# A change to a kernel

A Trainium2 kernel in raw Bass. Each change is traced through the code before it is run; then its result is given, and at the end why.

## The inputs

From the reference program:

~~~python
kernel_name = 'mk_xattn_ffn_d2_seqx_r8_83f753'
~~~

The reference program's inputs, by name, type and shape:

~~~text
x: float32 [8, 128, 512]
ctx_4096: float32 [8, 128, 512]
L0_xattn_Wq: float32 [512, 512]
L0_xattn_bq: float32 [512]
L0_xattn_Wk: float32 [512, 128]
L0_xattn_bk: float32 [128]
L0_xattn_Wv: float32 [512, 128]
L0_xattn_bv: float32 [128]
L0_xattn_Wo: float32 [512, 512]
L0_xattn_bo: float32 [512]
L0_ffn_gate_w: float32 [16, 512]
L0_ffn_bias: float32 [16]
L0_ffn_Wg: float32 [16, 256, 512]
L0_ffn_Wu: float32 [16, 256, 512]
L0_ffn_Wd: float32 [16, 512, 256]
L0_ffn_Sg: float32 [256, 512]
L0_ffn_Su: float32 [256, 512]
L0_ffn_Sd: float32 [512, 256]
L1_xattn_Wq: float32 [512, 4096]
L1_xattn_Wk: float32 [512, 512]
L1_xattn_Wv: float32 [512, 512]
L1_xattn_Wo: float32 [4096, 512]
L1_ffn_weight: float32 [512, 512]
L1_ffn_lora_A: float32 [8, 512, 16]
L1_ffn_lora_B: float32 [8, 16, 512]
L1_ffn_gw1: float32 [32, 512]
L1_ffn_gb1: float32 [32]
L1_ffn_ln_gamma: float32 [32]
L1_ffn_ln_beta: float32 [32]
L1_ffn_gw2: float32 [8, 32]
L1_ffn_gb2: float32 [8]
~~~

## The kernel

This version passes the check below. Parts that the changes do not touch are left out, as marked.

~~~python
from contextlib import ExitStack
import concourse.bass as bass
from concourse import mybir
F32 = mybir.dt.float32
F32R = mybir.dt.float32r
U32 = mybir.dt.uint32
ALU = mybir.AluOpType
ACT = mybir.ActivationFunctionType
AX = mybir.AxisListType
P = 128
B = 8
D = 512
KT = D // P
HB = B // 2
HT = HB * P
LN_EPS = 1e-5
H0, KV0, HD0 = 32, 8, 16
G0 = H0 // KV0
E0, TOP0, I0 = 16, 4, 256
IT = I0 // P
H1, KV1 = 32, 4
UH = 4
UNITS = H1 // UH
SCALE0 = 0.25
SCALE1 = float(P) ** -0.5
E1, TOP1, R1 = 8, 2, 16
# ... lines 27 to 34 stand in the diff
    def wait(self, *tokens):
        for t in tokens:
            if t is None:
                continue
            sem, value = t
            if self.seen.get(sem.name, 0) < value:
                self.eng.wait_ge(sem, value)
                self.seen[sem.name] = value
    def did(self, ins):
        self.count += 1
        ins.then_inc(self.sem, 1)
        return (self.sem, self.count)
    def last(self):
        return (self.sem, self.count)
class Ring:
    def __init__(self, bufs):
        self.bufs, self.reader, self.at = bufs, [None] * len(bufs), 0
    def take(self):
        i = self.at % len(self.bufs)
        self.at += 1
        return i, self.bufs[i], self.reader[i]
    def release(self, i, token):
        self.reader[i] = token
class Landing(Ring):
    def __init__(self, bufs, sems):
        super().__init__(bufs)
        self.sems, self.fills = sems, [0] * len(bufs)
    def filled(self, i, ins):
        self.fills[i] += 1
        ins.then_inc(self.sems[i], 16)
        return (self.sems[i], 16 * self.fills[i])
def three(hi_lo_a, hi_lo_b):
    (ah, al), (bh, bl) = hi_lo_a, hi_lo_b
    return (ah, bh), (ah, bl), (al, bh)
def layers_kernel(nc, A, out):
    with ExitStack() as whole:
        scope = [whole]
        def sb(name, shape, dt=F32):
            return scope[-1].enter_context(nc.sbuf_tensor(name, shape, dt))
        def pair(name, shape):
            return sb(name + "_hi", shape, F32R), sb(name + "_lo", shape, F32R)
        def sem(name):
            return whole.enter_context(nc.semaphore(name))
        pe = Queue(nc.tensor, sem("pe_done"))
        act = Queue(nc.scalar, sem("act_done"))
        dve = Queue(nc.vector, sem("dve_done"))
        pool = Queue(nc.gpsimd, sem("pool_done"))
        sp = Queue(nc.sync, sem("sp_unused"))
        def load(dst, src, sem_):
            nc.sync.dma_start(dst, src).then_inc(sem_, 16)
            return (sem_, 16)
        def loaded(name, dst, src):
            return load(dst, src, sem("ld_" + name))
        def split(hi, lo, src, ready, free=None, hi_on=None):
            if hi_on is pool:
                pool.wait(*ready, free)
                t = pool.did(nc.gpsimd.tensor_copy(hi, src))
            else:
                act.wait(*ready, free)
                t = act.did(nc.scalar.activation(hi, src, ACT.Copy))
            dve.wait(t, *ready, free)
            return dve.did(nc.vector.tensor_tensor(lo, src, hi.bitcast(F32), ALU.subtract))
        def mm_group(dst, pairs, mark=True):
            pairs = list(pairs)
            for n, (a, b) in enumerate(pairs):
                ins = nc.tensor.matmul(dst, a, b, start=(n == 0), stop=(n == len(pairs) - 1))
            return pe.did(ins) if mark else None
# ... lines 102 to 105 left out
        bank = [whole.enter_context(nc.psum_tensor(f"bank{i}", [P, 512], F32)) for i in range(8)]
        x = sb("x", [P, B, D])
        x_ready = [None] * B
        xnA = pair("xnA", [P, KT, HT])
        consts = sb("consts", [P, CONST])
        ident = consts[:, C_ID:C_ID + P]
# ... lines 112 to 119 left out
        t_const = loaded("consts", consts[:, :], A["consts"])
        s_x = [sem(f"ld_x{b}") for b in range(B)]
        def layer_norm(tiles, dest, banks, dest_free=None):
            b0 = tiles[0]
            for b in tiles:
                dve.wait(x_ready[b])
# ... lines 126 to 128 left out
            act.wait(t, t_const)
            r = rstd[:, b0:b0 + len(tiles)]
            t = act.did(nc.scalar.activation(r, moments[:, b0:b0 + len(tiles), 1], ACT.Sqrt, bias=eps))
            dve.wait(t)
            t_r = dve.did(nc.vector.reciprocal(r, r))
            for n, b in enumerate(tiles):
                i, buf, free = xn_ring.take()
                dve.wait(t_r, free)
                t = dve.did(nc.vector.tensor_scalar(buf[:, :], x[:, b, :], moments[:, b, 0:1],
                                                    rstd[:, b:b + 1], ALU.subtract, ALU.mult))
                j, ps, ps_free = banks.take()
                pe.wait(t, t_const, ps_free)
                for k in range(KT):
                    ins = nc.tensor.transpose(ps[:, k * P:(k + 1) * P], buf[:, k * P:(k + 1) * P], ident)
                t = pe.did(ins)
                xn_ring.release(i, t)
                cols = slice((b % HB) * P, (b % HB + 1) * P)
                ps3 = ps[:, :].rearrange("p (k t) -> p k t", k=KT)
                t = split(dest[0][:, :, cols], dest[1][:, :, cols], ps3, [t], dest_free)
                banks.release(j, t)
            return t
        with ExitStack() as phase:
            scope.append(phase)
            ctxT = pair("ctx0", [P, KT, HT])
            w_raw = sb("w0_raw", [P, KT, D])
            wq = pair("wq0", [P, KT, D])
            wkv = pair("wkv0", [P, 2, KT, P])
            wo = pair("wo0", [P, KT, D])
# ... lines 157 to 184 stand in the diff
            t_bk = loaded("bk0", bk[:, :], A["bk0"])
            t_bv = loaded("bv0", bv[:, :], A["bv0"].broadcast_to([P, P]))
            t_bo = loaded("bo0", bo[:, :], A["bo0"].broadcast_to([P, D]))
            for b in range(HB, B):
                x_ready[b] = load(x[:, b, :], A["x"][b], s_x[b])
            t_zero = []
            for hi, lo in vp:
                for half_ in (hi, lo):
                    t_zero.append(pool.did(nc.gpsimd.memset(half_[:, :, :].bitcast(F32), 0.0)))
# ... lines 194 to 202 stand in the diff
            sp.wait(t_w["q"])
# ... lines 204 to 221 stand in the diff
                j, ps, free = banks.take()
                pe.wait(free, t_c, t_w["kv"])
                t = mm_group(ps[:, :], [q for k in range(KT) for q in three(
                    (wkv[0][:, 0, k, :], wkv[1][:, 0, k, :]), (ctxT[0][:, k, :], ctxT[1][:, k, :]))])
                act.wait(t, t_bk, kT_free)
                t = act.did(nc.scalar.activation(kT[0][:, :], ps[:, :], ACT.Identity, bias=bk[:, 0:1]))
                dve.wait(t)
                t_k = dve.did(nc.vector.scalar_tensor_tensor(
                    out=kT[1][:, :], in0=ps[:, :], scalar=bk[:, 0:1], in1=kT[0][:, :].bitcast(F32),
                    op0=ALU.add, op1=ALU.subtract))
                banks.release(j, t_k)
                j, ps, free = banks.take()
                pe.wait(free)
                for b in range(HB):
                    t = mm_group(ps[:, b * P:(b + 1) * P], [q for k in range(KT) for q in three(
                        (ctxT[0][:, k, b * P:(b + 1) * P], ctxT[1][:, k, b * P:(b + 1) * P]),
                        (wkv[0][:, 1, k, :], wkv[1][:, 1, k, :]))])
                ctx_free = t
                dve.wait(t, t_bv, v_free)
                t_v = dve.did(nc.vector.tensor_tensor(
                    v[:, :, :], ps[:, :].rearrange("p (b c) -> p b c", b=HB),
                    bv[:, :].unsqueeze(1).broadcast_to([P, HB, P]), ALU.add))
                banks.release(j, t_v)
                for m in range(KT):
                    j, ps, free = banks.take()
                    pe.wait(free, t_xn, t_w["q"])
                    t = mm_group(ps[:, :], [q for k in range(KT) for q in three(
                        (wq[0][:, k, m * P:(m + 1) * P], wq[1][:, k, m * P:(m + 1) * P]),
                        (xnA[0][:, k, :], xnA[1][:, k, :]))])
                    xn_free = t
                    act.wait(t, t_bq, qT_free)
                    t = act.did(nc.scalar.activation(qT[0][:, m, :], ps[:, :], ACT.Identity, bias=bq[:, m:m + 1]))
                    dve.wait(t)
                    t_q = dve.did(nc.vector.scalar_tensor_tensor(
# ... lines 256 to 407 stand in the diff
            scope.append(phase)
            xnB = pair("xnB", [P, KT, HT])
            xnT = [xnA, xnB]
            CH = 512
            raw = [sb(f"wf_raw{i}", [P, 3, 2, CH]) for i in range(2)]
            wf = [pair(f"wf{i}", [P, 3, 2, CH]) for i in range(2)]
            s_act = [sb(f"silu{i}", [P, HT]) for i in range(2)]
            z = [sb(f"z{i}", [P, HT]) for i in range(2)]
            zs = [pair(f"zs{i}", [P, IT, HT]) for i in range(2)]
            gate_raw = sb("gate_raw", [P, KT, E0])
            gate = pair("gate", [P, KT, E0])
            gbias = sb("gbias", [P, E0])
            sc = sb("sc", [P, B, E0])
            mx = sb("mxf", [P, B, 8])
            mi_ = sb("mif", [P, B, 8], U32)
            mif = sb("mifl", [P, B, TOP0])
            oh = sb("ohf", [P, B, TOP0, E0])
            cw = sb("cw", [P, B, E0])
            ssum = sb("ssum", [P, B])
            land = Landing(raw, [sem(f"ld_wf{i}") for i in range(2)])
            wf_ring = Ring(wf)
            up = Ring(bank[0:4])
            down = Ring(bank[4:8])
            s_ring, z_ring, zs_ring = Ring(s_act), Ring(z), Ring(zs)
            experts = list(range(E0 + 1))
            fetched, ready, chunks = {}, {}, []
            def fetch(e):
                i, buf, free = land.take()
                sp.wait(free)
                fetched[e] = (i, buf, land.filled(i, nc.sync.dma_start(
                    buf[:, :, :, :], A["wffn"][e])))
            def queue_split(e):
                i, buf, t_in = fetched[e]
                j, dst, free = wf_ring.take()
                ready[e] = [j, dst, None]
                def piece(a, c):
                    def go():
                        t = split(dst[0][:, a, c, :], dst[1][:, a, c, :], buf[:, a, c, :], [t_in], free)
                        ready[e][2] = t
                        if (a, c) == (2, 1):
                            land.release(i, t)
                            if e + 2 <= E0:
                                fetch(e + 2)
                    return go
                chunks.extend((e, piece(a, c)) for a in range(3) for c in range(2))
# ... lines 453 to 463 left out
            def hidden(e, h):
                j, w, t_w_ = ready[e]
                zj, zbuf, zfree = zs_ring.take()
                for it in range(IT):
# ... lines 468 to 477 left out
                    sj, sbuf, sfree = s_ring.take()
# ... lines 479 to 489 left out
            def output(e, h, zj, zbuf, t_z):
                j, w, t_w_ = ready[e]
                for b in range(HB):
# ... lines 493 to 498 left out
                    dve.wait(t, x_ready[tile])
# ... lines 500 to 511 left out
            def top(src, mx_, idx, idxf, onehot, k, n_exp, t):
# ... lines 513 to 516 left out
                for b in range(B):
                    t = dve.did(nc.vector.max_index(idx[:, b, :], mx_[:, b, :], src[:, b, :]))
                dve.wait(t)
                t = dve.did(nc.vector.tensor_copy(idxf[:, :, :], idx[:, :, 0:k]))
                dve.wait(t, t_const)
# ... lines 522 to 524 left out
            gj, gps, free = down.take()
            pe.wait(free, t_g, t_xn[1])
            for b in range(B):
                h, cols = b // HB, slice((b % HB) * P, (b % HB + 1) * P)
                t = mm_group(gps[:, b * E0:(b + 1) * E0], [q for k in range(KT) for q in three(
                    (xnT[h][0][:, k, cols], xnT[h][1][:, k, cols]), (gate[0][:, k, :], gate[1][:, k, :]))])
            act.wait(t)
            t = act.did(nc.scalar.activation(sc[:, :, :], gps[:, 0:B * E0].rearrange("p (b e) -> p b e", b=B),
# ... lines 533 to 535 left out
            t = dve.did(nc.vector.tensor_tensor(
                sc[:, :, :], sc[:, :, :], gbias[:, :].unsqueeze(1).broadcast_to([P, B, E0]), ALU.add))
            t = top(sc, mx, mi_, mif, oh, TOP0, E0, t)
            dve.wait(t)
            t = dve.did(nc.vector.tensor_reduce(cw[:, :, :], oh[:, :, :, :].rearrange("p b k e -> p b e k"),
                                                AX.X, ALU.add))
            dve.wait(t)
            t = dve.did(nc.vector.tensor_tensor(cw[:, :, :], cw[:, :, :], sc[:, :, :], ALU.mult))
            t2 = dve.did(nc.vector.tensor_reduce(ssum[:, :], mx[:, :, 0:TOP0], AX.X, ALU.add))
            dve.wait(t2)
            t2 = dve.did(nc.vector.tensor_scalar(ssum[:, :], ssum[:, :], 1e-20, None, ALU.add))
            dve.wait(t2)
            t2 = dve.did(nc.vector.reciprocal(ssum[:, :], ssum[:, :]))
            dve.wait(t2)
            t_cw = dve.did(nc.vector.tensor_tensor(
                cw[:, :, :], cw[:, :, :], ssum[:, :].unsqueeze(2).broadcast_to([P, B, E0]), ALU.mult))
            before = None
            for e in experts:
                if e + 1 <= E0:
                    queue_split(e + 1)
                for h in range(2):
                    z_ = hidden(e, h)
                    if before:
                        output(*before)
                    before = (e, h, *z_)
                    if h == 0:
                        background(3)
                    else:
                        background(6)
            output(*before)
            fence()
            scope.pop()
        with ExitStack() as phase:
            scope.append(phase)
            kT = pair("k1T", [P, KV1, 2, HT])
            v = pair("v1", [P, 2, HB, D])
            head = [pair(f"w1q{i}", [P, KT, P]) for i in range(4)]
            outw = [pair(f"w1o{i}", [P, D]) for i in range(2 * UH)]
            raw = [sb(f"w1_raw{i}", [P, D]) for i in range(2)]
            qT = [pair(f"q1T{i}", [P, UH, HT]) for i in range(2)]
            pr = [sb(f"p1_{i}", [P, UH, 2 * P]) for i in range(2)]
            pT = pair("p1T", [P, 2, UH * P])
            aT = pair("a1T", [P, UH * P])
            mx = [sb(f"mx1_{i}", [P, 4 * UH]) for i in range(2)]
            land = Landing(raw, [sem(f"ld_w1{i}") for i in range(2)])
            head_ring, out_ring = Ring(head), Ring(outw)
            s_ring = Ring(bank[0:4])
            t_ring = Ring(bank[4:6])
            o_ring, y_ring = Ring(bank[6:7]), Ring(bank[7:8])
            pr_ring = Ring(pr)
            q_free = [None, None]
            pT_free = [None, None]
            aT_free = None
            xn_free = None
# ... lines 590 to 597 left out
            for half in range(2):
# ... lines 599 to 608 left out
            def fetch():
                if loads:
                    name, n, ring = loads.pop(0)
                    i, buf, free = land.take()
                    sp.wait(free)
                    t = land.filled(i, nc.sync.dma_start(buf[:, :], A[name][n]))
                    splits.append((ring, i, buf, t))
            def weight():
                if not splits:
                    return
                ring, i, buf, t_in = splits.pop(0)
                j, dst, free = ring.take()
# ... lines 621 to 630 left out
            def project(w, t_w_, src, t_src, dst, dst_free):
                sj, ps, free = s_ring.take()
# ... lines 633 to 638 left out
            s_ctx = [sem(f"ld_ctx1{i}") for i in range(2)]
            n_ctx = [0, 0]
            for half in range(2):
                ctxT = qT[1]
                for k in range(KT):
                    xj, xbuf, xfree = xn_ring.take()
                    sp.wait(xfree)
                    nc.sync.dma_start(xbuf[:, :], A["ctxT"][half][:, k, :]).then_inc(s_ctx[xj], 16)
                    n_ctx[xj] += 16
                    t_c = split(ctxT[0][:, k, :], ctxT[1][:, k, :], xbuf[:, :], [(s_ctx[xj], n_ctx[xj])], q_free[1])
# ... lines 649 to 653 left out
                for g in range(KV1):
                    _, t_kc = project(wk[g][1], wk[g][2], ctxT, [t_c],
# ... lines 656 to 660 left out
                def value_tiles(part, src, t_src):
                    for b in range(HB):
                        cols = slice(b * P, (b + 1) * P)
                        sj, ps, free = s_ring.take()
# ... lines 665 to 670 left out
                t_cfree, _ = value_tiles(0, ctxT, [t_c])
# ... lines 672 to 680 left out
                steps = [(u, b) for u in range(UNITS) for b in range(HB)]
                state, t_qs = {}, {}
                def query(u, h):
                    nonlocal xn_free
                    j, w, t_w_ = have["head"].pop(0)
                    dst = qT[u % 2]
                    t, t2 = project(w, t_w_, xnA, [t_xn], (dst[0][:, h, :], dst[1][:, h, :]), q_free[u % 2])
                    head_ring.release(j, t)
                    xn_free = t
                    t_qs[u] = t2
                def scores(i):
                    u, b = steps[i]
                    g = u * UH // (H1 // KV1)
                    tok = slice(b * P, (b + 1) * P)
                    q = qT[u % 2]
                    st = state[i] = {"s": []}
                    for pr_ in range(UH // 2):
                        sj, ps, free = s_ring.take()
# ... lines 699 to 707 left out
                def softmax_max(i):
                    st = state[i]
                    j, _, free = pr_ring.take()
# ... lines 711 to 717 left out
                    st["nb"] = dve.did(nc.vector.tensor_scalar(m[:, UH:2 * UH], m[:, 0:UH], -SCALE1, None, ALU.mult))
                def softmax_exp(i):
# ... lines 720 to 722 left out
                    act.wait(st["nb"], st["free"])
                    for n, (sj, ps, _) in enumerate(st["s"]):
                        for hh in range(2):
                            h = 2 * n + hh
                            t = act.did(nc.scalar.activation(
                                pr[j][:, h, :], ps[:, hh * 2 * P:(hh + 1) * 2 * P], ACT.Exp,
                                bias=m[:, UH + h:UH + h + 1], scale=SCALE1,
                                accum_out=m[:, 2 * UH + h:2 * UH + h + 1]))
                        s_ring.release(sj, t)
                    st["e"] = t
                def softmax_norm(i):
                    st = state[i]
                    j = st["j"]
                    m = mx[j]
                    dve.wait(st["e"])
                    t = dve.did(nc.vector.reciprocal(m[:, 3 * UH:4 * UH], m[:, 2 * UH:3 * UH]))
                    pool.wait(t, st["e"])
                    for h in range(UH):
                        t = pool.did(nc.gpsimd.tensor_scalar(
                            pr[j][:, h, :], pr[j][:, h, :], m[:, 3 * UH + h:3 * UH + h + 1],
                            1.0, ALU.mult, ALU.mult))
                    st["p"] = t
                def turn(i):
                    st = state[i]
                    st["pT"] = []
                    for part in range(2):
                        tj, ps, free = t_ring.take()
                        pe.wait(free, st["p"], t_const)
                        for h in range(UH):
                            ins = nc.tensor.transpose(ps[:, h * P:(h + 1) * P],
                                                      pr[st["j"]][:, h, part * P:(part + 1) * P], ident)
                        t = pe.did(ins)
                        t2 = split(pT[0][:, part, :], pT[1][:, part, :], ps[:, :], [t], pT_free[part])
                        t_ring.release(tj, t2)
                        st["pT"].append(t2)
                    pr_ring.release(st["j"], t)
                def attend(i):
                    nonlocal aT_free
                    st = state[i]
                    u, b = steps[i]
                    g = u * UH // (H1 // KV1)
                    oj, ps, free = o_ring.take()
                    pe.wait(free)
                    prs = []
                    for part in range(2):
                        vv = tuple(q[:, part, b, g * P:(g + 1) * P] for q in v)
                        prs += three(vv, (pT[0][:, part, :], pT[1][:, part, :]))
                    for n, (a, c) in enumerate(prs):
                        pe.wait(st["pT"][n // 3])
                        ins = nc.tensor.matmul(ps[:, :], a, c, start=(n == 0), stop=(n == 5))
                        if n % 3 == 2:
                            t = pT_free[n // 3] = pe.did(ins)
                    t2 = split(aT[0][:, :], aT[1][:, :], ps[:, :], [t], aT_free)
                    o_ring.release(oj, t2)
                    st["a"] = t2
                def project_out(i):
                    nonlocal aT_free
                    st = state.pop(i)
                    u, b = steps[i]
                    if b == 0:
                        wos[u] = [have["out"].pop(0) for _ in range(UH)]
                    ws = wos[u]
                    yj, ps, free = y_ring.take()
                    pe.wait(free, st["a"], *[w[2] for w in ws])
                    t = mm_group(ps[:, :], [q for h in range(UH) for q in three(
                        (aT[0][:, h * P:(h + 1) * P], aT[1][:, h * P:(h + 1) * P]),
                        (ws[h][1][0][:, :], ws[h][1][1][:, :]))])
                    aT_free = t
                    if b == HB - 1:
                        for w in ws:
                            out_ring.release(w[0], t)
                    tile = half * HB + b
                    dve.wait(t, x_ready[tile])
                    t = dve.did(nc.vector.tensor_tensor(x[:, tile, :], ps[:, :], x[:, tile, :], ALU.add))
                    x_ready[tile] = t
                    y_ring.release(yj, t)
# ... lines 799 to 826 left out
        with ExitStack() as phase:
# ... lines 828 to 842 left out
            mx = sb("mxg", [P, B, 8])
# ... lines 844 to 864 left out
            for b in range(B):
                h, cols = b // HB, slice((b % HB) * P, (b % HB + 1) * P)
# ... lines 867 to 870 left out
            for n in range(3):
                tiles = list(range(3 * n, min(3 * n + 3, B)))
                k = len(tiles)
                src = small_banks[n][:, 0:k * SMALL].rearrange("p (b c) -> p b c", b=k)
                bs = slice(tiles[0], tiles[0] + k)
                dve.wait(t_small[tiles[-1]], t_vec)
                t_h = dve.did(nc.vector.tensor_tensor(
                    h_[:, bs, :], src[:, :, P:SMALL],
                    vecs[:, 0:G1].unsqueeze(1).broadcast_to([P, k, G1]), ALU.add))
                act.wait(t_h)
                t_tmp = act.did(nc.scalar.activation(tmp[:, bs, :], src[:, :, 0:P], ACT.Copy))
            main_ring = Ring(bank[5:8])
            def dense(b):
                h, cols = b // HB, slice((b % HB) * P, (b % HB + 1) * P)
# ... lines 885 to 888 left out
                dve.wait(t, x_ready[b])
# ... lines 890 to 905 left out
            dve.wait(t_h)
# ... lines 907 to 926 left out
            act.wait(dve.last())
            t = act.did(nc.scalar.activation(gk[:, :, :], gk[:, :, :], ACT.Exp))
            cps = bank[0]
            pe.wait(t_oh, lo_ring.reader[0], t_const)
# ... lines 931 to 939 left out
            for k in range(TOP1):
                v_(TT(oh[:, :, k, :], oh[:, :, k, :], bc(gk[:, :, k], E1), ALU.mult))
                v_(TT(oh[:, :, k, :], oh[:, :, k, :],
                      allowed[:, k, :].unsqueeze(1).broadcast_to([P, B, E1]), ALU.mult))
            v_(TT(w1[:, :, :], oh[:, :, 0, :], oh[:, :, 1, :], ALU.add))
            dve.wait(t_tmp)
            t4 = tmp[:, :, :].rearrange("p b (e r) -> p b e r", e=E1)
            t_w1 = v_(TT(t4, t4, w1[:, :, :].unsqueeze(3).broadcast_to([P, B, E1, R1]), ALU.mult))
            while dense_left:
                dense(dense_left.pop(0))
            turn_ring, lora_ring, la_ring = Ring(bank[0:2]), Ring(bank[2:5]), Ring(lo_a)
            turn_ring.release(0, t_w1)
            s_out = sem("stored")
            for b in range(B):
                tj, ps, free = turn_ring.take()
                pe.wait(free, t_w1)
                t = pe.did(nc.tensor.transpose(ps[:, 0:P], tmp[:, b, :], ident))
                aj, abuf, afree = la_ring.take()
                t = split(abuf[0][:, :], abuf[1][:, :], ps[:, 0:P], [t], afree)
                turn_ring.release(tj, t)
                rj, ps, free = lora_ring.take()
                pe.wait(free, t, t_lb)
                t = mm_group(ps[:, :], three((abuf[0][:, :], abuf[1][:, :]), (lb[0][:, :], lb[1][:, :])))
                la_ring.release(aj, t)
                dve.wait(t, x_ready[b])
                t = dve.did(nc.vector.tensor_tensor(x[:, b, :], ps[:, :], x[:, b, :], ALU.add))
                lora_ring.release(rj, t)
                sp.wait(t)
                nc.sync.dma_start(out[b], x[:, b, :]).then_inc(s_out, 16)
            nc.sync.wait_ge(s_out, 16 * B)
            scope.pop()
def constants():
    import numpy as np
    c = np.zeros((P, CONST), np.float32)
    c[:, C_ID:C_ID + P] = np.eye(P)
    for m in range(KT):
        for col in range(P):
            j, d = col // (G0 * HD0), col % HD0
# ... lines 978 to 984 stand in the diff
def layout(i):
    import numpy as np
    def rows(w):
        return w.reshape(w.shape[0] // P, P, w.shape[1]).transpose(1, 0, 2)
    def row(v):
        return v.reshape(1, -1)
    a = {k: np.asarray(v) for k, v in i.items()}
    wffn = np.stack([
        np.stack([rows(w.T).reshape(P, 2, 512) for w in (g, u, d)], axis=1)
        for g, u, d in [(a["L0_ffn_Sg"], a["L0_ffn_Su"], a["L0_ffn_Sd"]),
                        *zip(a["L0_ffn_Wg"], a["L0_ffn_Wu"], a["L0_ffn_Wd"])]])
    by_head = lambda w: rows(w).reshape(P, KT, w.shape[1] // P, P).transpose(2, 0, 1, 3).reshape(-1, P, D)
    lora_a = a["L1_ffn_lora_A"].transpose(1, 0, 2).reshape(D, E1 * R1)
    laid = {
        "consts": constants(),
        "x": a["x"],
        "ctxT": rows(a["ctx_4096"].reshape(B * P, D).T).reshape(P, KT, 2, HT).transpose(2, 0, 1, 3),
        "wq0": rows(a["L0_xattn_Wq"]),
        "wkv0": np.stack([rows(a["L0_xattn_Wk"]), rows(a["L0_xattn_Wv"])], axis=1),
        "wo0": a["L0_xattn_Wo"].reshape(KV0, G0, HD0, D).transpose(0, 2, 1, 3).reshape(P, G0, D),
        "bq0": a["L0_xattn_bq"].reshape(KT, P).T,
        "bk0": a["L0_xattn_bk"].reshape(P, 1),
        "bv0": row(a["L0_xattn_bv"]),
        "bo0": row(a["L0_xattn_bo"]),
        "gate0": rows(a["L0_ffn_gate_w"].T),
        "gbias0": row(a["L0_ffn_bias"]),
# ... lines 1011 to 1015 left out
        "wm1": rows(a["L1_ffn_weight"].T),
        "ws1": rows(np.concatenate([lora_a, a["L1_ffn_gw1"].T], axis=1)),
        "lb1": a["L1_ffn_lora_B"].reshape(E1 * R1, D),
        "vecs1": row(np.concatenate([a["L1_ffn_gb1"], a["L1_ffn_ln_gamma"], a["L1_ffn_ln_beta"], a["L1_ffn_gb2"]])),
# ... lines 1020 to 1022 left out
def kernel(**inputs):
# ... lines 1024 to 1027 left out
    A = {name: nc.dram_tensor("in_" + name, a.shape, mybir.dt.from_np(a.dtype), kind="ExternalInput").ap()
# ... lines 1029 to 1033 left out
~~~

## The check

Each version is built for the chip and then run in the instruction-level simulator with its race detector on. The run must end, and the outputs must be finite and agree with the reference within bounds. A version can fail by a data race, a semaphore race, a deadlock, NaN or inf, wrong values, a read of memory that it has not written, or a refusal by the build. The simulator fills memory that was never written with NaN and refuses most reads of bytes that still belong to an earlier tile.

## Change 1, to the kernel above

~~~diff
--- before.py
+++ after.py
@@ -27,8 +27,8 @@
 G1 = 4 * E1
 SMALL = P + G1
 CAPACITY = int(3.0 * B * P / E1)
-C_ID, C_SEL, C_ONES, C_MASK, C_IOTA, C_EPS = 0, 128, 640, 768, 770, 786
-CONST = 787
+C_ID, C_SEL, C_ONES, C_MASK, C_IOTA, C_EPS = 0, 128, 640, 768, 772, 788
+CONST = 789
 class Queue:
     def __init__(self, eng, sem):
         self.eng, self.sem, self.count, self.seen = eng, sem, 0, {}
@@ -157,28 +157,26 @@
             sel = sb("sel", [P, KT, P], F32R)
             qT = pair("q0T", [P, KT, HT])
             kT = pair("k0T", [P, HT])
-            kd = pair("k0d", [P, KT, 2, HT])
+            kd = [pair(f"k0d{i}", [P, KT, G0, P]) for i in range(2)]
             v = sb("v0", [P, HB, P])
             vp = [pair(f"v0p{i}", [P, KV0, P]) for i in range(2)]
             bq = sb("bq0", [P, KT])
             bk = sb("bk0", [P, 1])
             bv = sb("bv0", [P, P])
             bo = sb("bo0", [P, D])
-            pr = [sb(f"p0_{i}", [P, 16, P]) for i in range(2)]
+            ctxT_raw = sb("ctx0_raw", [P, KT, HT])
+            PR = 4
+            pr = sb("p0", [P, PR, G0, P])
+            sx = sb("sx0", [P, PR, 4, G0])
             pT = [pair(f"p0T{i}", [P, HT]) for i in range(2)]
             aT = pair("a0T", [P, G0 * P])
-            mx = [sb(f"mx0_{i}", [P, 16]) for i in range(2)]
-            nb = [sb(f"nb0_{i}", [P, 16]) for i in range(2)]
-            sm = [sb(f"sm0_{i}", [P, 16]) for i in range(2)]
-            ri = [sb(f"ri0_{i}", [P, 16]) for i in range(2)]
-            ctxT_raw = pr[1][:, :, :].rearrange("p a c -> p (a c)").rearrange("p (k t) -> p k t", k=KT)
-            small_raw = pr[0][:, 0:2 * KT, :].rearrange("p (n k) c -> p n k c", n=2)
-            mask = consts[:, C_MASK:C_MASK + 2]
+            small_raw = pr[:, 0:2, :, :]
+            mask = consts[:, C_MASK:C_MASK + G0]
             s_ctx = sem("ld_ctx0")
             for b in range(HB):
                 x_ready[b] = load(x[:, b, :], A["x"][b], s_x[b])
             t_wq = loaded("wq0", w_raw[:, :, :], A["wq0"])
-            nc.sync.dma_start(ctxT_raw, A["ctxT"][0]).then_inc(s_ctx, 16)
+            nc.sync.dma_start(ctxT_raw[:, :, :], A["ctxT"][0]).then_inc(s_ctx, 16)
             t_ctx = (s_ctx, 16)
             t_kv = loaded("wkv0", small_raw, A["wkv0"])
             t_bq = loaded("bq0", bq[:, :], A["bq0"])
@@ -194,9 +192,9 @@
             dve.wait(t_const)
             t_sel = dve.did(nc.vector.tensor_copy(
                 sel[:, :, :], consts[:, C_SEL:C_SEL + KT * P].rearrange("p (m c) -> p m c", m=KT)))
-            banks = Ring(bank[4:8])
-            s_banks = bank[0:4]
-            s_free = [None] * 4
+            banks = Ring(bank[0:4])
+            s_ring, t_ring = Ring(bank[0:3]), Ring(bank[3:5])
+            o_ring, y_ring = Ring(bank[5:6]), Ring(bank[6:8])
             t_w = {}
             for k in range(KT):
                 t_w["q"] = split(wq[0][:, k, :], wq[1][:, k, :], w_raw[:, k, :], [t_wq])
@@ -204,18 +202,18 @@
             t_wo = loaded("wo0", w_raw[:, :, :], A["wo0"])
             for n in range(2):
                 t_w["kv"] = split(wkv[0][:, n], wkv[1][:, n], small_raw[:, n], [t_kv])
-            qT_free = kT_free = kd_free = v_free = None
-            xn_free = ctx_free = None
-            pr_ring, pT_ring = Ring(pr), Ring(pT)
-            vp_free = [None, None]
-            aT_free = None
+            qT_free = kT_free = v_free = xn_free = ctx_free = aT_free = None
+            pr_ring, pT_ring, kd_ring, vp_ring = Ring(range(PR)), Ring(pT), Ring(kd), Ring(vp)
             for half in range(2):
                 t_xn = layer_norm(range(half * HB, half * HB + HB), xnA, banks, xn_free)
                 for k in range(KT):
                     t_c = split(ctxT[0][:, k, :], ctxT[1][:, k, :], ctxT_raw[:, k, :], [t_ctx], ctx_free)
                 if half == 0:
                     pr_ring.release(0, t_w["kv"])
-                    pr_ring.release(1, t_c)
+                    pr_ring.release(1, t_w["kv"])
+                    sp.wait(t_c)
+                    nc.sync.dma_start(ctxT_raw[:, :, :], A["ctxT"][1]).then_inc(s_ctx, 16)
+                    t_ctx = (s_ctx, 32)
                 for b in range(half * HB, half * HB + HB):
                     pool.wait(t_xn, t_bo)
                     x_ready[b] = pool.did(nc.gpsimd.tensor_tensor(x[:, b, :], x[:, b, :], bo[:, :], ALU.add))
@@ -256,152 +254,163 @@
                         out=qT[1][:, m, :], in0=ps[:, :], scalar=bq[:, m:m + 1],
                         in1=qT[0][:, m, :].bitcast(F32), op0=ALU.add, op1=ALU.subtract))
                     banks.release(j, t_q)
-                for m in range(KT):
-                    j, ps, free = banks.take()
-                    pe.wait(free, t_k, t_sel)
-                    t = mm_group(ps[:, :], [(sel[:, m, :], kT[0][:, :]), (sel[:, m, :], kT[1][:, :])])
-                    kT_free = t
-                    act.wait(t, kd_free)
-                    for par in range(2):
-                        t_h = act.did(nc.scalar.activation(kd[0][:, m, par, :], ps[:, :], ACT.Copy,
-                                                           scale=mask[:, par:par + 1]))
-                    dve.wait(t_h)
-                    for par in range(2):
-                        t_kd = dve.did(nc.vector.scalar_tensor_tensor(
-                            out=kd[1][:, m, par, :], in0=ps[:, :], scalar=mask[:, par:par + 1],
-                            in1=kd[0][:, m, par, :].bitcast(F32), op0=ALU.mult, op1=ALU.subtract))
-                    banks.release(j, t_kd)
                 if half == 0:
                     for k in range(KT):
                         t_w["o"] = split(wo[0][:, k, :], wo[1][:, k, :], w_raw[:, k, :], [t_wo])
-                    sp.wait(t_w["o"])
-                    ctxT_raw = w_raw
-                    nc.sync.dma_start(ctxT_raw[:, :, :], A["ctxT"][1]).then_inc(s_ctx, 16)
-                    t_ctx = (s_ctx, 32)
-                steps = [(b, mp) for b in range(HB) for mp in range(2)]
-                state = {}
+                for ring, first in ((s_ring, 0), (t_ring, 3)):
+                    for n in range(len(ring.bufs)):
+                        if first + n < 4:
+                            ring.release(n, banks.reader[first + n])
+                units = [(b, kv) for b in range(HB) for kv in range(KV0)]
+                row, state = {}, {}
+                def keys_repeat(b):
+                    st = row.setdefault(b, {})
+                    j, ps, free = y_ring.take()
+                    pe.wait(free, t_k, t_sel)
+                    cols = slice(b * P, (b + 1) * P)
+                    for m in range(KT):
+                        t = mm_group(ps[:, m * P:(m + 1) * P], [(sel[:, m, :], kT[0][:, cols]),
+                                                                (sel[:, m, :], kT[1][:, cols])])
+                    st["rep"] = (j, ps, t)
+                    st["kd"] = kd_ring.take()
+                def keys_mask(b, g):
+                    st = row[b]
+                    j, ps, t = st["rep"]
+                    kj, buf, free = st["kd"]
+                    src = ps[:, :].rearrange("p (m c) -> p m c", m=KT)
+                    dve.wait(t, free)
+                    t = dve.did(nc.vector.tensor_scalar(buf[0][:, :, g, :], src, mask[:, g:g + 1], None, ALU.mult))
+                    dve.wait(t)
+                    st["t_kd"] = dve.did(nc.vector.scalar_tensor_tensor(
+                        out=buf[1][:, :, g, :], in0=src, scalar=mask[:, g:g + 1],
+                        in1=buf[0][:, :, g, :].bitcast(F32), op0=ALU.mult, op1=ALU.subtract))
+                    if g == G0 - 1:
+                        y_ring.release(j, st["t_kd"])
+                def values_spread(b):
+                    st = row[b]
+                    w, buf, free = st["vp"] = vp_ring.take()
+                    dst = [bass.AP(tensor=q.tensor, offset=q.offset, ap=[list(q.ap[0]), [P + HD0, KV0], [1, HD0]])
+                           for q in (h[:, :, :].rearrange("p a c -> p (a c)") for h in buf)]
+                    act.wait(*t_zero)
+                    st["t_v"] = split(dst[0], dst[1], v[:, b, :].rearrange("p (a d) -> p a d", a=KV0), [t_v], free)
                 def scores(i):
-                    b, mp = steps[i]
-                    tok = slice(b * P, (b + 1) * P)
-                    ts = [None] * 4
-                    for mi in range(2):
-                        m = 2 * mp + mi
-                        for n in range(3):
-                            qs, ks = (0, 0, 1)[n], (0, 1, 0)[n]
-                            for r in range(4):
-                                rows = slice(32 * r, 32 * r + 32)
-                                pe.wait(s_free[r], t_q, t_kd)
-                                ins = nc.tensor.matmul(
-                                    s_banks[r][:, mi * 256:(mi + 1) * 256], qT[qs][rows, m, tok],
-                                    kd[ks][rows, m, :, tok], start=(n == 0), stop=(n == 2))
-                                if mi == 1 and n == 2:
-                                    ts[r] = pe.did(ins)
-                    state[i] = {"s": ts}
+                    b, kv = units[i]
+                    rows, m = slice(64 * (kv % 2), 64 * (kv % 2) + 64), kv // 2
+                    kb = row[b]["kd"][1]
+                    sj, ps, free = s_ring.take()
+                    pe.wait(free, t_q, row[b]["t_kd"])
+                    t = mm_group(ps[:, :], three(
+                        tuple(q[rows, m, b * P:(b + 1) * P] for q in qT),
+                        tuple(k[rows, m, :, :] for k in kb)))
+                    if kv == KV0 - 1:
+                        kd_ring.release(row[b]["kd"][0], t)
+                    state[i] = {"s": (sj, ps, t)}
                 def softmax_max(i):
                     st = state[i]
-                    j, _, free = pr_ring.take()
-                    st["j"], st["free"] = j, free
-                    for r in range(4):
-                        dve.wait(st["s"][r])
-                        t = dve.did(nc.vector.tensor_reduce(
-                            mx[j][:, 4 * r:4 * r + 4], s_banks[r][:, :].rearrange("p (h k) -> p h k", h=4),
-                            AX.X, ALU.max))
+                    sj, ps, t = st["s"]
+                    j, _, free = st["pr"] = pr_ring.take()
                     dve.wait(t)
-                    st["nb"] = dve.did(nc.vector.tensor_scalar(nb[j][:, :], mx[j][:, :], -SCALE0, None, ALU.mult))
+                    t = dve.did(nc.vector.tensor_reduce(sx[:, j, 0, :], ps[:, :].rearrange("p (h k) -> p h k", h=G0),
+                                                        AX.X, ALU.max))
+                    dve.wait(t)
+                    st["nb"] = dve.did(nc.vector.tensor_scalar(sx[:, j, 1, :], sx[:, j, 0, :], -SCALE0, None, ALU.mult))
                 def softmax_exp(i):
                     st = state[i]
-                    j = st["j"]
-                    act.wait(st["nb"], st["free"])
-                    for r in range(4):
-                        for h in range(4):
-                            n = 4 * r + h
-                            t = act.did(nc.scalar.activation(
-                                pr[j][:, n, :], s_banks[r][:, h * P:(h + 1) * P], ACT.Exp,
-                                bias=nb[j][:, n:n + 1], scale=SCALE0, accum_out=sm[j][:, n:n + 1]))
-                        s_free[r] = t
+                    sj, ps, _ = st["s"]
+                    j, _, free = st["pr"]
+                    act.wait(st["nb"], free)
+                    for g in range(G0):
+                        t = act.did(nc.scalar.activation(
+                            pr[:, j, g, :], ps[:, g * P:(g + 1) * P], ACT.Exp,
+                            bias=sx[:, j, 1, g:g + 1], scale=SCALE0, accum_out=sx[:, j, 2, g:g + 1]))
+                    s_ring.release(sj, t)
                     st["e"] = t
                 def softmax_norm(i):
                     st = state[i]
-                    j = st["j"]
+                    j = st["pr"][0]
                     dve.wait(st["e"])
-                    t = dve.did(nc.vector.reciprocal(ri[j][:, :], sm[j][:, :]))
+                    t = dve.did(nc.vector.reciprocal(sx[:, j, 3, :], sx[:, j, 2, :]))
                     pool.wait(t, st["e"])
-                    for n in range(16):
-                        t = pool.did(nc.gpsimd.tensor_scalar(pr[j][:, n, :], pr[j][:, n, :], ri[j][:, n:n + 1],
+                    for g in range(G0):
+                        t = pool.did(nc.gpsimd.tensor_scalar(pr[:, j, g, :], pr[:, j, g, :], sx[:, j, 3, g:g + 1],
                                                              1.0, ALU.mult, ALU.mult))
                     st["p"] = t
-                def values(i):
+                def turn(i):
+                    st = state[i]
+                    j = st["pr"][0]
+                    tj, ps, free = t_ring.take()
+                    pe.wait(free, st["p"], t_const)
+                    for g in range(G0):
+                        ins = nc.tensor.transpose(ps[:, g * P:(g + 1) * P], pr[:, j, g, :], ident)
+                    t = pe.did(ins)
+                    pr_ring.release(j, t)
+                    pj, buf, free = pT_ring.take()
+                    t = split(buf[0][:, :], buf[1][:, :], ps[:, :], [t], free)
+                    t_ring.release(tj, t)
+                    st["pT"] = (pj, buf, t)
+                def attend(i):
+                    b, kv = units[i]
+                    st = state.pop(i)
+                    pj, buf, t = st["pT"]
+                    if kv == 0:
+                        row[b]["o"] = o_ring.take()
+                    oj, ops, free = row[b]["o"]
+                    w, vbuf, _ = row[b]["vp"]
+                    pe.wait(t, row[b]["t_v"], free)
+                    for n, (a_, c_) in enumerate(three((vbuf[0][:, kv, :], vbuf[1][:, kv, :]),
+                                                       (buf[0][:, :], buf[1][:, :]))):
+                        ins = nc.tensor.matmul(ops[:, :], a_, c_, start=(kv == 0 and n == 0),
+                                               stop=(kv == KV0 - 1 and n == 2))
+                    t = pe.did(ins)
+                    pT_ring.release(pj, t)
+                    if kv == KV0 - 1:
+                        vp_ring.release(w, t)
+                        row[b]["a"] = split(aT[0][:, :], aT[1][:, :], ops[:, :], [t], aT_free)
+                        o_ring.release(oj, row[b]["a"])
+                def project_out(b):
                     nonlocal aT_free
-                    st = state.pop(i)
-                    b, mp = steps[i]
-                    j = st["j"]
-                    if mp == 0:
-                        w = b % 2
-                        diag = [q[:, :, :].rearrange("p a c -> p (a c)") for q in vp[w]]
-                        src = v[:, b, :].rearrange("p (a d) -> p a d", a=KV0)
-                        dst = [bass.AP(tensor=q.tensor, offset=q.offset, ap=[list(q.ap[0]), [P + HD0, KV0], [1, HD0]])
-                               for q in diag]
-                        t = split(dst[0], dst[1], src, [t_v, *t_zero], vp_free[w])
-                        st_v[b] = t
-                        o_bank[b] = banks.take()
-                    oj, ops, ofree = o_bank[b]
-                    w = b % 2
-                    todo = []
-                    for kv in range(4):
-                        tj, tps, tfree = banks.take()
-                        if tj == oj:
-                            tj, tps, tfree = banks.take()
-                        pe.wait(tfree, st["p"], t_const)
-                        for g in range(G0):
-                            mi, r, par = kv // 2, 2 * (kv % 2) + g // 2, g % 2
-                            ins = nc.tensor.transpose(tps[:, g * P:(g + 1) * P],
-                                                      pr[j][:, 4 * r + 2 * mi + par, :], ident)
-                        t = pe.did(ins)
-                        if kv == 3:
-                            pr_ring.release(j, t)
-                        pj, pbuf, pfree = pT_ring.take()
-                        t = split(pbuf[0][:, :], pbuf[1][:, :], tps[:, :], [t], pfree)
-                        banks.release(tj, t)
-                        todo.append((4 * mp + kv, pj, pbuf, t))
-                        if kv >= 1:
-                            pv(b, *todo[kv - 1])
-                    pv(b, *todo[3])
-                    if mp == 1:
-                        t = pe.last()
-                        vp_free[w] = t
-                        t_a = split(aT[0][:, :], aT[1][:, :], ops[:, :], [t], aT_free)
-                        banks.release(oj, t_a)
-                        yj, yps, yfree = banks.take()
-                        pe.wait(yfree, t_a, t_w["o"])
-                        t = mm_group(yps[:, :], [q for g in range(G0) for q in three(
-                            (aT[0][:, g * P:(g + 1) * P], aT[1][:, g * P:(g + 1) * P]),
-                            (wo[0][:, g, :], wo[1][:, g, :]))])
-                        aT_free = t
-                        tile = half * HB + b
-                        dve.wait(t, x_ready[tile])
-                        t = dve.did(nc.vector.tensor_tensor(x[:, tile, :], yps[:, :], x[:, tile, :], ALU.add))
-                        x_ready[tile] = t
-                        banks.release(yj, t)
-                def pv(b, kv, pj, pbuf, t):
-                    w = b % 2
-                    oj, ops, ofree = o_bank[b]
-                    pe.wait(t, st_v[b], ofree)
-                    for n, (a, c) in enumerate(three((vp[w][0][:, kv, :], vp[w][1][:, kv, :]),
-                                                     (pbuf[0][:, :], pbuf[1][:, :]))):
-                        ins = nc.tensor.matmul(ops[:, :], a, c, start=(kv == 0 and n == 0),
-                                               stop=(kv == KV0 - 1 and n == 2))
-                    pT_ring.release(pj, pe.did(ins))
-                st_v, o_bank = {}, {}
-                for i in range(len(steps) + 1):
-                    if i < len(steps):
+                    yj, yps, yfree = y_ring.take()
+                    pe.wait(yfree, row[b]["a"], t_w["o"])
+                    t = mm_group(yps[:, :], [q for g in range(G0) for q in three(
+                        (aT[0][:, g * P:(g + 1) * P], aT[1][:, g * P:(g + 1) * P]),
+                        (wo[0][:, g, :], wo[1][:, g, :]))])
+                    aT_free = t
+                    tile = half * HB + b
+                    dve.wait(t, x_ready[tile])
+                    t = dve.did(nc.vector.tensor_tensor(x[:, tile, :], yps[:, :], x[:, tile, :], ALU.add))
+                    x_ready[tile] = t
+                    y_ring.release(yj, t)
+                keys_repeat(0)
+                for g in range(G0):
+                    keys_mask(0, g)
+                values_spread(0)
+                LAG_T, LAG_A = 2, 3
+                n_units = len(units)
+                for i in range(n_units + LAG_A + 1):
+                    b, kv = divmod(i, KV0)
+                    if i < n_units:
                         scores(i)
+                    if 1 <= i <= n_units:
+                        softmax_norm(i - 1)
+                    if i < n_units:
                         softmax_max(i)
                         softmax_exp(i)
-                        softmax_norm(i)
-                    if i >= 1:
-                        values(i - 1)
-                qT_free = kd_free = pe.last()
+                    if LAG_T <= i < n_units + LAG_T:
+                        turn(i - LAG_T)
+                    if LAG_A <= i < n_units + LAG_A:
+                        attend(i - LAG_A)
+                    if b + 1 < HB:
+                        if kv == 1:
+                            keys_repeat(b + 1)
+                            values_spread(b + 1)
+                        if 2 <= kv < 2 + G0:
+                            keys_mask(b + 1, kv - 2)
+                    if i > LAG_A and (i - LAG_A) % KV0 == 0:
+                        project_out((i - LAG_A) // KV0 - 1)
+                qT_free = kT_free = pe.last()
                 v_free = dve.last()
+                for n, ring in ((0, s_ring), (1, s_ring), (2, s_ring), (3, t_ring)):
+                    banks.release(n, ring.reader[n % 3])
             fence()
             scope.pop()
         with ExitStack() as phase:
@@ -978,7 +987,7 @@
             c[(2 * m + j) * HD0 + d, C_SEL + m * P + col] = 1.0
     c[:, C_ONES:C_ONES + P] = 1.0
     for p in range(P):
-        c[p, C_MASK + (p // HD0) % 2] = 1.0
+        c[p, C_MASK + (p // HD0) % G0] = 1.0
     c[:, C_IOTA:C_IOTA + 16] = np.arange(16)
     c[:, C_EPS] = LN_EPS
     return c
~~~

### Trace

1. Hunks in order.
- Constants: mask widens from 2 to 4 columns (768..771), iota moves to 772..787, eps to 788, `CONST` to 789.
- Buffers: `kd` becomes two pairs `[P,4,4,128]`; `ctxT_raw` gets its own tensor; `pr` becomes `[P,4,4,128]`; `sx` replaces mx/nb/sm/ri; `small_raw` is `pr[:,0:2]`.
- Banks: `banks` moves to 0..3, overlaid by `s_ring` 0..2, `t_ring` 3..4, `o_ring` 5, `y_ring` 6..7.
- New rings: `kd_ring` and `vp_ring`, two slots each; `pr_ring` now has four. The second context load moves to just after `t_c`.
- Main loop: units `(b, kv)`, 32 per half, with `LAG_T = 2` and `LAG_A = 3`. `keys_repeat`, `keys_mask` and `values_spread` run ahead for row b+1.
- `constants()`: mask modulus becomes `G0`.

2. Does the space grow? Bytes per partition: `kd` was 2 x 16384 = 32768 and is now 4 x 8192 = 32768. The two `pr` tensors were 16384; now `pr` 8192 plus `ctxT_raw` 8192. The statistics go from 512 to 256 and consts gains 8. The total falls by 248.

3. Is the mask algebra right? `sel` puts key row `(2m+j)*16+d` in column `col`, with `j = col // 64` and `d = col % 16`. Mask g keeps partitions with `(p // 16) % 4 == g`. Query partition p of block m is head 8m + p//16, hence kv = 2m + p//64 and g = (p//16)%4. `scores` takes rows 64*(kv%2)..+64 and `m = kv // 2`, moving operand `[64,4,128]` = 512 columns, one bank. The g-th 128 columns hold that head's scores, so the values are right. Row tiles 0 and 64 alternate, on neighbouring banks of `s_ring`; reuse of a bank three units later waits for the `softmax_exp` token, so two row tiles never meet in one bank.

4. Does `keys_repeat` destroy partial sums? Four groups go into one bank, each finished before the next `start=True`. The Trainium skill's PSUM page says the start clears bits and not data, and no group is left open. The operands of `keys_mask` are one PSUM tensor, a `[P,1]` scalar, and SBUF `buf[0]` starting at partition 0; the lo instruction is preceded by `dve.wait(t)`. `dve.wait(t_const)` stands ahead of the `sel` copy and covers `mask`.

5. Are the raw buffers handed over? The load `A["ctxT"][1]` follows `sp.wait(t_c)`, a DVE token whose own wait covered the ACT read. `pr` slots 0 and 1, which hold the `wkv0` bytes, are released with `t_w["kv"]`, and `softmax_exp` waits on `free`. Slots 2 and 3 had no earlier user.

6. Bank handover: `ring.release(n, banks.reader[first + n])` covers banks 0..3 with n = 0,1,2 in `s_ring` and n = 0 in `t_ring`. Back again, `ring.reader[n % 3]` gives s 0,1,2 and t 0 for bank 3. All match.

7. Is the `kd` slot free when taken? Row 0 takes slot 0, row 1 takes slot 1 at i=1, row 2 takes slot 0 at i=9. The release is in `scores(7)` at i=7, before i=9, so the token is present. Row 3 takes slot 1 at i=17, after the release at i=15. `scores(8)` at i=8 needs `t_kd` of row 1, complete with g=3 at i=5.

8. `y_ring`: row 0 repeat slot 0, row 1 repeat slot 1 (released i=5), row 2 repeat slot 0 at i=9 (released i=13), `project_out(0)` slot 1 at i=11, row 3 repeat slot 0 at i=17, `project_out(1)` slot 1 at i=19. Each take comes after its slot's release. `o_ring`: `attend(7)` at i=10 releases bank 5, and `attend(8)` takes it at i=11.

9. Is the `vp` slot free in the same way? `values_spread` does `w, buf, free = st["vp"] = vp_ring.take()`. Row 0 takes slot 0 before the loop. Row 1 takes slot 1 at i=1. Row 2 takes slot 0 at i=9, since `divmod(9, 8)` is (1, 1) and `kv == 1` calls `values_spread(b + 1)`. The release is in `attend`, `if kv == KV0 - 1: vp_ring.release(w, t)`, which for row 0 is unit 7. `attend(i - LAG_A)` reaches unit 7 at i=10. At i=9 only `attend(6)` has been emitted.

10. So at i=9 of half 0 `vp_ring.reader[0]` is still None, and `free` is None. `act.wait(*t_zero)` was met long ago; `split` waits `t_v`, also met. ACT writes `vp[0][0]` with row 2's values, then DVE writes `vp[0][1]`. Meanwhile `attend(6)` reads block 6 of the slot and `attend(7)`, emitted later, reads block 7: `three((vbuf[0][:, kv, :], vbuf[1][:, kv, :]), ...)`. The diagonal destination, step P+16 over eight blocks, touches columns 96..111 of block 6 and 112..127 of block 7, so the bytes overlap.

11. Does some other wait order them by accident? ACT before this write: `turn(7)`'s split waits for the PE transposes of unit 7, issued before `attend(6)`, so nothing has waited for `attend(6)`. `attend(7)` on PE waits its `pT` token from `turn(7)` (DVE, emitted before the spread), `row[0]["t_v"]` (older) and `free`. PE work at i=10 ahead of it: `scores(10)` waits the exp of unit 7 and `t_kd` of row 1, both older; `turn(8)` waits the Pool token of unit 8, whose reciprocal was emitted earlier in i=9, and bank 3's release by `turn(6)`. `keys_repeat(2)` on PE waits for slot 0 of `y_ring`, released in `keys_mask(0, 3)`. None is later than the spread, so write and reads stay unordered in both directions.

12. The pattern repeats: row 3 takes slot 1 at i=17 while row 1's last `attend(15)` comes at i=18, so the reader there is None too. In half 1 row 2 gets a stale token. If the write lands first, `attend(7)` uses row 2's values for kv 7 and the numbers are also wrong.

13. Remaining places. `pT_ring`: `turn(i-2)` takes a slot last read by the attend of two units earlier, emitted in the previous trip. `pr` slot reuse: unit i+4 comes after `turn(i)` at i+2. `aT` for row 1 at i=18 follows `project_out(0)` at i=11. No cycle of waits appears, since every token awaited is from an earlier emission.

14. Weighing: the spread into a two-slot `vp` ring, one trip before the release, is unordered on every schedule. Wrong values would depend on timing and come behind it. Space, shapes, banks and constants hold. The forecast is a data race between the ACT/DVE writes of `values_spread(2)` and the PE reads of `attend(6)` and `attend(7)` on `vp[0]`.

Verdict before the run: it fails with a data race (chance of passing: 4 in 100).

### Result

The version failed with a data race.

~~~text
RaceCondition: Single-core race (core 0)
WRITE(v0p0_hi) without proper synchronization with prior op READ(v0p0_hi) which is PE instruction #222, but this WRITE is only synchronized with PE instructions through #220.
Prior Instruction I-686 :  PE Matmult out=[dt.float32@bank5_set:[[512, 128], [1, 512]]] in=[dt.float32r@p0T0_lo_set:[[512, 128], [1, 512]], dt.float32r@v0p0_hi_set+768:[[1024, 128], [1, 128]]] start_tensor_calc=False stop_tensor_calc=False tile_size=(128, 128) tile_position=(0, 0) 
Current Instruction I-696 : ACT Activation out=[dt.float32r@v0p0_hi_set:[[1024, 128], [144, 8], [1, 16]]] in=[dt.float32@v0_set+256:[[512, 128], [1, 128]], 0, 1, 0] func=ActivationFunctionType.Copy  update:S[act_done]++1
~~~

## Trying a fix

Steps 9 to 11 found this. I-696 is `values_spread(2)`, since `v0_set+256` is row 2; I-686, PE #222, is `attend(6)`, since `v0p0_hi_set+768` is block 6. ACT is synchronised only through PE #220. The spread must be emitted after `attend(7)` releases the slot.

~~~diff
--- before.py
+++ after.py
@@ -403,4 +403,5 @@
                         if kv == 1:
                             keys_repeat(b + 1)
+                        if kv == LAG_A - 1:
                             values_spread(b + 1)
                         if 2 <= kv < 2 + G0:
~~~

The spread for row 2 now follows `attend(7)` within trip 10, and row 3 follows `attend(15)` in trip 18, so `free` is the final PE read token. First uses are at trips 19 and 27, hence no cyclic wait. Space and counts stay unchanged. The other rings of this phase were traced and take their slots after release in both halves. The remaining risk is a fault that the early stop hid, perhaps in the bank handover to half 1. Chance of passing: 90 in 100.

The patched version passed the check.

The pass confirms that the race is gone and that the check finds no second fault behind it; the patched version was not run on a chip. It cures the fault and keeps both slots, giving up one trip of lead for rows 1 to 3, which row 1 did not need. "The spread must be emitted after `attend(7)`" holds for two slots only: with a third `vp` pair, row 2 would take an unused slot in half 0 and an already released one in half 1.

## Why change 1 failed

A ring's `take` hands out only the token already recorded, so the release of a slot's previous user has to be emitted first, unless another wait orders the new write after that user's last read. Before the change, `vp_free[w] = t` was emitted before the next split into that slot read it.

The hazard is not limited to the simulator. The Trainium skill's overview says engines run in parallel and meet only through semaphores, so row 2's values can overwrite blocks 6 and 7 while row 0 needs them. Not run on a chip.

The trace in hindsight. The forecast was right, by the right cause. Steps 9 to 11 hold and decided it. The message confirms the `attend(6)` half of the pair; the `attend(7)` half and row 3 at i=17 follow from the code, but the message does not report them. The wrong values raised in step 12 share this cause, and the patched version lacks it because the spread now follows the release. The pass also supports the closings on `kd_ring`, `y_ring`, `o_ring`, the mask algebra and the bank handover. No deciding step rested on left-out lines.

To carry over. When a change runs a producer ahead of lagged consumers through a ring whose `take` returns the last recorded reader, compare the trip of each take with the trip that emits the previous user's release, from the first reuse of a slot. If the take comes first, the token is None or stale, and the slot's reuse races unless another wait orders it.
